# A change to a kernel

A Trainium2 kernel in Tile for eight cores. Each change is traced through the code before it is run; then its result is given, and at the end why.

## The inputs

From the reference program:

~~~python
kernel_name = 'mk_seq_preln_d2_jaxref_r8_5f078e'
~~~

The reference program's inputs, by name, type and shape, before any split over the cores:

~~~text
L0_attn_x: bfloat16 [4, 1024, 128]
L0_attn_Wq: bfloat16 [1024, 128]
L0_attn_Wk: bfloat16 [1024, 128]
L0_attn_Wv: bfloat16 [1024, 128]
L0_attn_Wo: bfloat16 [128, 1024]
L0_ffn_gate_w: bfloat16 [8, 128]
L0_ffn_gate_b: bfloat16 [8]
L0_ffn_expert_bias: bfloat16 [8]
L0_ffn_w1: bfloat16 [8, 128, 512]
L0_ffn_b1: bfloat16 [8, 512]
L0_ffn_w2: bfloat16 [8, 512, 128]
L0_ffn_b2: bfloat16 [8, 128]
L1_attn_wq: bfloat16 [128, 128]
L1_attn_w_down: bfloat16 [128, 64]
L1_attn_wk_up: bfloat16 [64, 128]
L1_attn_wv_up: bfloat16 [64, 128]
L1_attn_wo: bfloat16 [128, 128]
L1_ffn_gate_w: bfloat16 [8, 128]
L1_ffn_w1: bfloat16 [8, 128, 352]
L1_ffn_w2: bfloat16 [8, 352, 128]
L1_ffn_w3: bfloat16 [8, 128, 352]
L1_ffn_sw1: bfloat16 [128, 192]
L1_ffn_sw2: bfloat16 [192, 128]
L1_ffn_sw3: bfloat16 [128, 192]
~~~

## The kernel

This version passes the check below. Parts that the changes do not touch are left out, as marked.

~~~python
import math
import ml_dtypes
import numpy as np
import concourse.bass as bass
from concourse import mybir
from concourse.libnrt import (
    PhysicalAddress,
    get_dma_mask_from_physical,
    logical_to_physical_core_id,
)
BF = mybir.dt.bfloat16
F32 = mybir.dt.float32
ACTF = mybir.ActivationFunctionType
ALU = mybir.AluOpType
POOL = mybir.EngineType.Pool
ORDERED = {mybir.EngineType.PE, mybir.EngineType.DVE, mybir.EngineType.Activation, POOL}
P = 128
NBLK = 8
SB = 64
H0 = 16
DH0 = 64
CLAMP = 50.0
NE = 8
# ... lines 24 to 27 left out
EPS = 1e-5
NP = 4
def input_shard_spec():
    return {"L0_attn_x": (("core_a", "core_b"), None, None)}
# ... lines 32 to 40 left out
    row = np.arange(P) % 8
# ... lines 42 to 52 left out
    return ident, np.stack([m0, m1], 2), np.stack([cos, sin], 2), gm
def _route(arm, dst_rank):
    base = arm.logical - arm.logical % 8
    phys = logical_to_physical_core_id(base + dst_rank, arm.node_id_4 & 1, trn_type="TRN2")
    pa = PhysicalAddress.from_phys(phys)
    return pa, get_dma_mask_from_physical(arm.pa.phys, phys)
def _rows(j):
    a = [(2 * j + 1, 0, SB)] + [(kb, 0, P) for kb in range(2 * j, -1, -1)]
    n = {0: 2, 1: 4, 2: 3, 3: 4}[j]
    rows = [a[:n]] + ([a[n:]] if a[n:] else [])
    out = []
    for r in rows:
        o, row = 0, []
        for kb, _, w in r:
            row.append((kb, o, w))
            o += w
        out.append((row, o))
    return out
SENDS = [range(0, 2), range(2, 3), range(3, 4)]
class Tl:
    def __init__(self, key, make):
        self.key, self.make, self.t = key, make, None
        self.writer, self.readers, self.users, self.ready = None, [], [], 0.0
    def __getitem__(self, idx):
        return self.t[idx]
class Op:
    def __init__(self, i, engs, fn, reads, writes, label):
        self.i, self.engs, self.fn, self.reads, self.writes, self.label = i, engs, fn, reads, writes, label
        self.deps, self.succ, self.news = {}, [], []
        self.prio, self.start, self.end, self.eng = 0.0, None, None, None
        self.tail, self.extra = 0.0, {}
class Planner:
    CROSS, SAME = 0.22, 0.08
    def __init__(self, caps):
        self.ops, self.caps, self.held, self.group = [], caps, [], ""
    def op(self, engs, reads, writes, fn, after=(), tail=0.0, floor=0.0, label="", hold=0.0):
        o = Op(len(self.ops), engs, fn, reads, writes, label)
        o.tail, o.floor, o.boost, o.hold = tail, floor, self.group, hold
        for t in reads:
            o.floor = max(o.floor, t.ready)
            for w in t.writer or ():
                o.deps[w.i] = 0
        for t in writes:
            o.floor = max(o.floor, t.ready)
            if t.writer is None:
                t.writer = []
                o.news.append(t)
            for w in t.writer:
                o.deps[w.i] = 0
            for w in t.readers:
                if w is not o:
                    o.deps[w.i] = 0
        for a, lat in after:
            o.deps[a.i] = lat
        for t in writes:
            if t.readers:
                t.readers = []
            t.writer = t.writer + [o] if len(t.writer) < 64 else t.writer + [o]
        for t in reads:
            t.readers.append(o)
        for t in set(reads) | set(writes):
            t.users.append(o)
        self.ops.append(o)
        return o
    def plan(self, weight, boosts):
        ops = self.ops
        for o in ops:
            o.succ, o.start, o.end, o.eng = [], None, None, None
            for d in o.deps:
                ops[d].succ.append(o)
# ... lines 123 to 138 left out
        order = []
        def ready(o, e):
            t = o.floor
            for d, lat in o.deps.items():
                p = ops[d]
                t = max(t, p.end + max(lat, self.SAME if p.eng == e else self.CROSS))
            need = {}
            for n in o.news:
# ... lines 147 to 153 left out
        while avail:
# ... lines 155 to 175 left out
            avail.remove(o)
            o.start, o.eng, o.end = t, e, t + o.engs[e]
            free[e] = o.end
            if o.hold:
# ... lines 180 to 196 left out
        order.sort(key=lambda o: (o.start, o.i))
        return order
def kernel(tc, ins, outs):
    nc = tc.nc
    PE, DVE, ACT, GP, SP = nc.tensor, nc.vector, nc.scalar, nc.gpsimd, nc.sync
# ... lines 202 to 215 left out
    CAPS = {"S": 2, "m": 3, "po": 1, "pt": 9, "qm": 8, "qz": 4, "th": 3, "at": 4, "w": 4, "aT": 4, "x1": 3, "xb": 4, "xT": 8,
# ... lines 217 to 221 left out
    ):
# ... lines 223 to 225 left out
        def nm(s):
            uid[0] += 1
            return f"{s}{uid[0]}"
        def keep(shape, dt, s):
            return wp.tile(shape, dt, name=s)
        def perm(shape, dt, s, ready=0.0):
            t = Tl(None, None)
            t.t = keep(shape, dt, s)
            t.writer, t.ready = [], ready
            return t
        def tmp(tag, shape, dt):
            pool = psp if tag in ("S", "m", "po") else wk
            n = nm(tag)
            return Tl(tag, lambda: pool.tile(shape, dt, name=n, tag=tag, bufs=CAPS[tag]))
        def small(w, dt=F32):
            n = nm("st")
            tag = f"st{w}" + ("b" if dt is BF else "")
            return Tl(None, lambda: wk.tile([P, w], dt, name=n, tag=tag, bufs=12))
        def op(engs, reads, writes, fn, **k):
            return cur[0].op(engs, reads, writes, fn, **k)
        mm_t = lambda k, n: k * max(0.032, n * 0.00052)
        dve_t = lambda n: 0.07 + 0.00104 * n
        act_t = lambda n: 0.06 + 0.000833 * n
        def pe(reads, writes, fn, t, **k):
            return op({"PE": t}, reads, writes, fn, **k)
        def dve(reads, writes, fn, n, k=1, **kw):
            return op({"DVE": k * 0.07 + 0.00104 * n}, reads, writes, fn, **kw)
        def gp(reads, writes, fn, t, **k):
            return op({"GP": t}, reads, writes, fn, **k)
        def evac(reads, writes, dst, src, n, act=True, **k):
            o = op({"DVE": dve_t(n), "ACT": act_t(n)} if act else {"DVE": dve_t(n)}, reads, writes, None, **k)
            o.fn = lambda: (ACT.copy if o.eng == "ACT" else DVE.tensor_copy)(dst(), src())
            return o
        T0 = 8.0
        xk = [perm([P, 2 + 2 * n, P], BF, f"xk{n}", T0 + 0.7 * n) for n in (0, 2)]
        xv = x[0].rearrange("(j r i) d -> r i j d", r=2, i=SB)
        for t, js in zip(xk, (slice(0, 2), slice(2, 8))):
            for half, sel in ((0, par), (SB, oth)):
                SP.dma_start(out=t[half : half + SB], in_=xv[bass.ds(sel, 1), :, js].rearrange("r i j d -> (r i) j d"))
        idt = perm([P, P], BF, "idt", T0 - 2)
        ACT.dma_start(out=idt[:], in_=d_id[:, :])
        wnat = {}
        for k, n in enumerate(("Wq", "Wk", "Wv")):
            t = tmp("w", [P, 8, P], BF)
            t.t, t.writer, t.ready = t.make(), [], T0 - 1 + k
            pl.held.append(t)
            src = ins["L0_attn_" + n][:, :]
            ACT.dma_start(
                out=t[:], in_=src.rearrange("(p c) d -> p c d", c=8) if n == "Wv" else src.rearrange("(c p) d -> p c d", p=P)
            )
            wnat[n] = t
        msk = perm([P, 2, 2 * SB], BF, "msk", T0 + 8)
        SP.dma_start(out=msk[:].rearrange("p a b -> p (a b)"), in_=d_m[bass.ds(par, 1)].rearrange("r p f -> (r p) f"))
        won = tmp("w", [P, 8, P], BF)
        won.t, won.writer, won.ready = won.make(), [], T0 + 14
        pl.held.append(won)
        SP.dma_start(out=won[:].rearrange("p a b -> p (a b)"), in_=ins["L0_attn_Wo"][:, :])
        xo = perm([P, NP, P], BF, "xo", T0 + 15)
        xo_v = x[0].rearrange("(t b r i) d -> r b i t d", r=2, b=2, i=SB)
        for b in range(2):
            SP.dma_start(
                out=xo[SB * b : SB * b + SB],
                in_=xo_v[bass.ds(par, 1), b].rearrange("r i t d -> (r i) t d"),
            )
        LATE = T0 + 15
        ones2 = perm([P, P], BF, "ones2", LATE)
        grow = perm([P, 8], BF, "grow", LATE)
        b2n = perm([8, P], BF, "b2n", LATE)
        b1n = perm([32, P], BF, "b1n", LATE)
        gnat = perm([16, P], BF, "gnat", LATE)
        neghalf = perm([P, 2], F32, "neghalf")
        V1 = [perm([P, 2, H0, DH0 + 1], BF, f"V1_{j}") for j in range(NP)]
        V3 = [perm([P, 2, H0, 9], BF, f"V3_{j}") for j in range(NP)]
        latB = [perm([P, 2, 2, SB], BF, f"lat{j}") for j in range(NP)]
        gath = [keep([P, 4, 2, n, P], BF, f"ga{i}") for i, n in enumerate(map(len, SENDS))]
        fins = perm([P, NP, P], BF, "fin")
        finp = [Tl(None, None) for _ in range(NP)]
# ... lines 303 to 321 left out
        onec = perm([P, 1], F32, "onec")
        GP.memset(neghalf[:], -0.5)
        GP.memset(onec[:], 1.0)
        GP.memset(grow[:], 0.0)
        GP.memset(ones2[:], 0.0)
        GP.memset(ones2[32:64], 1.0)
        for t in mkts + cmat:
            GP.memset(t[:], 0.0)
        GP.memset(wdn[:, 64:P], 0.0)
        GP.memset(wku[64:P], 0.0)
        GP.memset(wvu[64:P], 0.0)
        for t in (fw1, fw3):
            GP.memset(t[:, :, FF1:FP1], 0.0)
        for t in (sw1, sw3):
            GP.memset(t[:, SH1:256], 0.0)
        GP.memset(fw2[96:P, :, 2], 0.0)
        GP.memset(sw2[64:P, 1], 0.0)
        for t in latB:
            GP.memset(t[:], 0.0)
        for t in V1:
            DVE.memset(t[:, :, :, DH0 : DH0 + 1], 1.0)
        for t in V3:
            DVE.memset(t[:, :, :, 8:9], 1.0)
        for t in gath:
            GP.memset(t[:], 0.0)
        SP.dma_start(out=gnat[0:8], in_=ins["L0_ffn_gate_w"][:, :])
        SP.dma_start(out=gnat[8:16], in_=ins["L1_ffn_gate_w"][:, :])
        SP.dma_start(out=grow[32:33, :], in_=ins["L0_ffn_gate_b"][:].unsqueeze(0))
        SP.dma_start(out=grow[33:34, :], in_=ins["L0_ffn_expert_bias"][:].unsqueeze(0))
        SP.dma_start(out=b2n[:], in_=ins["L0_ffn_b2"][:, :])
        SP.dma_start(out=b1n[:], in_=ins["L0_ffn_b1"][:, :].rearrange("e (c p) -> (e c) p", p=P))
        SP.dma_start(out=w1[:], in_=ins["L0_ffn_w1"][:, :, :].rearrange("e d f -> d e f"))
        SP.dma_start(out=w2[:], in_=ins["L0_ffn_w2"][:, :, :].rearrange("e (c p) d -> p e c d", p=P))
        SP.dma_start(out=wq1[:, 0], in_=ins["L1_attn_wq"][:, :])
        SP.dma_start(out=wdn[:, 0:64], in_=ins["L1_attn_w_down"][:, :])
        SP.dma_start(out=wku[0:64, 0], in_=ins["L1_attn_wk_up"][:, :])
        SP.dma_start(out=wvu[0:64], in_=ins["L1_attn_wv_up"][:, :])
        SP.dma_start(out=wo1[:], in_=ins["L1_attn_wo"][:, :])
        SP.dma_start(
            out=rope[:].rearrange("p a t r i -> p (a t r i)"),
            in_=d_cs[bass.ds(par, 1)].rearrange("r p f -> (r p) f"),
        )
        SP.dma_start(out=gmt[:], in_=d_gm[:, :])
        SP.dma_start(out=fw1[:, :, 0:FF1], in_=ins["L1_ffn_w1"][:, :, :].rearrange("e d f -> d e f"))
        SP.dma_start(out=fw3[:, :, 0:FF1], in_=ins["L1_ffn_w3"][:, :, :].rearrange("e d f -> d e f"))
        for c in range(2):
            SP.dma_start(out=fw2[:, :, c], in_=ins["L1_ffn_w2"][:, 128 * c : 128 * c + 128, :].rearrange("e f d -> f e d"))
        SP.dma_start(out=fw2[0:96, :, 2], in_=ins["L1_ffn_w2"][:, 256:352, :].rearrange("e f d -> f e d"))
        SP.dma_start(out=sw1[:, 0:SH1], in_=ins["L1_ffn_sw1"][:, :])
        SP.dma_start(out=sw3[:, 0:SH1], in_=ins["L1_ffn_sw3"][:, :])
        SP.dma_start(out=sw2[:, 0], in_=ins["L1_ffn_sw2"][0:128, :])
        SP.dma_start(out=sw2[0:64, 1], in_=ins["L1_ffn_sw2"][128:192, :])
        def layernorm(rd, src, n, dst_t, dst):
            mv, rs, ve = small(2 * n), small(n), small(n)
            s6 = [small(6) for _ in range(n)]
            def stats():
                for i in range(n):
                    DVE.bn_stats(s6[i][:], src(i))
                for i in range(n):
                    DVE.bn_aggr(mv[:, 2 * i : 2 * i + 2], s6[i][:])
                DVE.tensor_scalar(ve[:], mv[:].rearrange("p (a b) -> p a b", b=2)[:, :, 1], EPS, None, ALU.add)
            dve(rd, s6 + [mv, ve], stats, 128 * n, 2 * n + 4)
            gp([ve, neghalf], [rs], lambda: GP.tensor_tensor(rs[:], ve[:], neghalf[:, 0:n], ALU.pow), 0.5)
            def norm():
                for i in range(n):
                    DVE.tensor_scalar(dst(i), src(i), mv[:, 2 * i : 2 * i + 1], rs[:, i : i + 1], ALU.subtract, ALU.mult)
            dve(rd + [mv, rs], [dst_t], norm, 128 * n, 2 * n)
        def transposes(rd, srcs, dst_t, dst, act=True, view=lambda t: t):
            n = len(srcs)
            pt = tmp("m", [P, n * P], BF)
            def run():
                for i, s in enumerate(srcs):
                    PE.transpose(pt[:, P * i : P * i + P], s(), idt[:])
            pe(rd + [idt], [pt], run, mm_t(n, P))
            evac([pt], [dst_t], dst, lambda: view(pt[:]), n * P * 0.55, act)
        xn = [perm([P, 2, P], BF, f"xn{j}") for j in range(NP)]
        xnT = [perm([P, 2, P], BF, f"xnT{j}") for j in range(NP)]
        wT = {"Wv": perm([P, 1024], BF, "T_Wv")}
        M0 = [perm([P, 4, P], BF, f"M0_{f}") for f in range(4)]
        woT = perm([P, 8, P], BF, "woT")
        qm = [[tmp("qm", [P, 4, P], BF) for f in range(4)] for j in range(NP)]
        gT = perm([P, 16], BF, "gT")
        nb1 = perm([P, 32], F32, "nb1")
# ... lines 405 to 414 left out
        flag = perm([1, 1], mybir.dt.int32, "flag")
        chainops = {}
        def ln_x(j):
            xs = (lambda i: xk[0][:, i]) if j == 0 else (lambda i: xk[1][:, 2 * j - 2 + i])
            layernorm([xk[j > 0]], xs, 2, xn[j], lambda i: xn[j][:, i])
            transposes(
                [xn[j]], [(lambda i=i: xn[j][:, i]) for i in range(2)], xnT[j],
                lambda: xnT[j][:].rearrange("p a b -> p (a b)"),
            )
        def w_trans(n):
            transposes(
                [wnat[n]], [(lambda c=c: wnat[n][:, c]) for c in range(8)], wT[n],
                lambda: wT[n][:].rearrange("p (a c) -> p c a", c=8), view=lambda t: t.rearrange("p (c a) -> p c a", c=8),
            )
        def m_heads(f):
            pm = tmp("m", [P, 4, P], F32)
            def run():
                for k in range(4):
                    c, a = 4 * (f // 2) + k, f % 2
                    sl = slice(SB * a, SB * a + SB)
                    PE.matmul(
                        pm[:, k], wnat["Wq"][sl, c], wnat["Wk"][sl, c], start=True, stop=True, tile_position=(SB * a, 0)
                    )
            pe([wnat["Wq"], wnat["Wk"]], [pm], run, 0.4)
            evac([pm], [M0[f]], lambda: M0[f][:], lambda: pm[:], 512)
        def q_proj(j, f):
            pq = tmp("m", [P, 4, P], F32)
            def run():
                for k in range(4):
                    PE.matmul(pq[:, k], M0[f][:, k], xnT[j][:, :, 0:SB], start=True, stop=True)
            pe([M0[f], xnT[j]], [pq], run, mm_t(4, 128))
            evac([pq], [qm[j][f]], lambda: qm[j][f][:], lambda: pq[:], 512)
        def v_proj(j, k, fh):
            pv = tmp("m", [P, 512], F32)
            pe(
                [wT["Wv"], xnT[j]], [pv],
                lambda: PE.matmul(pv[:], xnT[j][:, k], wT["Wv"][:, 512 * fh : 512 * fh + 512], start=True, stop=True),
                mm_t(1, 512),
            )
            evac(
                [pv], [V1[j]], lambda: V1[j][:, k, 8 * fh : 8 * fh + 8, 0:DH0],
                lambda: pv[:].rearrange("p (h d) -> p h d", d=DH0), 512,
            )
        def projs(j):
            for f in range(2):
                q_proj(j, 2 * f)
                q_proj(j, 2 * f + 1)
                for k in range(2):
                    v_proj(j, k, f)
        last = {}
        def pv_mms(j, pts, a, rhs_of, o):
            rows = _rows(j)
            lst = [(ri, kb, off, w) for ri in reversed(range(len(rows))) for kb, off, w in reversed(rows[ri][0])]
            for n, (ri, kb, off, w) in enumerate(lst):
                c0 = SB + off - (P - w)
                PE.matmul(o, pts[ri][:, a, c0 : c0 + P], rhs_of(kb), start=(n == 0), stop=(n == len(lst) - 1))
        def row(j, ri, rd, mm, layer):
            row_, tot = _rows(j)[ri]
            ps = tmp("S", [P, 2, 512], F32)
            pt = tmp("pt", [P, 2, 576], BF)
            def run():
                ps.t = ps.t or ps.make()
                for kb, off, w in row_:
                    for a in range(2):
                        mm(ps[:, a, off : off + w], a, kb, P - w)
            prev = [(last[("S", layer)], 0)] if ("S", layer) in last else []
            last[("S", layer)] = pe(rd, [ps], run, mm_t(len(row_) * 2, P) - (0.05 if ri == 0 else 0.0), after=prev, label="S")
            if ri == 0:
                gp([], [pt], lambda: GP.memset(pt[:, :, 0:SB], 0.0), 0.14, after=[(last[("S", layer)], 0)])
            act_prev = [(last[("A", layer)], 0)] if ("A", layer) in last else []
            if layer == 0:
                th = tmp("th", [P, 2, 512], F32)
                last[("A", 0)] = op(
                    {"ACT": act_t(2 * tot)}, [ps], [th],
                    lambda: ACT.activation(th[:, :, 0:tot], ps[:, :, 0:tot], ACTF.Tanh, scale=DH0 ** -0.5 / CLAMP),
                    after=act_prev, label=f"tanh{j}",
                )
                op(
                    {"ACT": 0.04 + act_t(2 * tot)}, [th], [pt],
                    lambda: ACT.activation(pt[:, :, SB : SB + tot], th[:, :, 0:tot], ACTF.Exp, scale=CLAMP), label=f"exp{j}",
                )
            else:
                last[("A", 1)] = op(
                    {"ACT": act_t(2 * tot)}, [ps], [pt],
                    lambda: ACT.activation(pt[:, :, SB : SB + tot], ps[:, :, 0:tot], ACTF.Exp, scale=8.0 ** -0.5),
                    after=act_prev, label=f"exp1{j}",
                )
            if ri == 0:
                gp(
                    [msk], [pt],
                    lambda: GP.tensor_tensor(
                        pt[:, :, SB : 3 * SB], pt[:, :, SB : 3 * SB],
                        msk[:, layer : layer + 1, :].to_broadcast([P, 2, 2 * SB]), ALU.mult,
                    ), 0.63,
                )
            return pt
        def attn0(j):
            at = [tmp("at", [P, 512], BF) for _ in range(2)]
            ats[j] = at
            vs = [V1[i] for i in range(j + 1)]
            nkb = 2 * j + 2
            for c in range(8):
                def mm(o, a, kb, q0, c=c):
                    PE.matmul(
                        o, xnT[kb // 2][:, kb % 2], qm[j][2 * (c // 4) + a][:, c % 4, q0:P], start=True, stop=True,
                    )
                rd = [xnT[i] for i in range(j + 1)] + qm[j][2 * (c // 4) : 2 * (c // 4) + 2]
                pts = [row(j, ri, rd, mm, 0) for ri in range(len(_rows(j)))]
                po = tmp("po", [P, 2, DH0 + 1], F32)
                def pv(c=c, pts=pts, po=po):
                    for a in range(2):
                        pv_mms(j, pts, a, lambda kb: V1[kb // 2][:, kb % 2, 2 * c + a], po[:, a])
                pe(pts + vs, [po], pv, mm_t(2 * nkb, 65), label=f"pv{j}")
                rl = rls[0][j]
                a_ = at[c // 4]
                def ev(po=po, rl=rl, a_=a_, c=c):
                    rv = rl[:, 2 * c : 2 * c + 2]
                    DVE.reciprocal(rv, po[:, :, DH0 : DH0 + 1].rearrange("p a b -> p (a b)"))
                    DVE.tensor_tensor(
                        a_[:, P * (c % 4) : P * (c % 4) + P].rearrange("p (a d) -> p a d", a=2),
                        po[:, :, 0:DH0], rv.unsqueeze(2).to_broadcast([P, 2, DH0]), ALU.mult,
                    )
                dve([po], [rl, a_], ev, 130, 2.5)
        def attn1(j):
            at = perm([P, P], BF, f"at1_{j}")
            at1s[j] = at
            nkb = 2 * j + 2
            for g in range(4):
                res = []
                for u in range(2):
                    def mm(o, a, kb, q0, u=u, g=g):
                        h = 4 * g + 2 * u + a
                        PE.matmul(
                            o, k1T[kb // 2][:, kb % 2].rearrange("p a b -> p (a b)"), q1z[j][h // 8][:, h % 8, q0:P],
                            start=True, stop=True,
                        )
                    rd = [k1T[i] for i in range(j + 1)] + [q1z[j][g // 2]]
                    res.append([row(j, ri, rd, mm, 1) for ri in range(len(_rows(j)))])
                po = tmp("po", [P, 4, 9], F32)
                def pv(g=g, res=res, po=po):
                    for i in range(4):
                        h = 4 * g + i
                        pv_mms(j, res[i // 2], i % 2, lambda kb: V3[kb // 2][:, kb % 2, h], po[:, i])
                pe(sum(res, []) + [V3[i] for i in range(j + 1)], [po], pv, mm_t(4 * nkb, 9), label=f"pw{j}")
                rl = rls[1][j]
                def ev(g=g, po=po, rl=rl):
                    rv = rl[:, 4 * g : 4 * g + 4]
                    DVE.reciprocal(rv, po[:, :, 8:9].rearrange("p a b -> p (a b)"))
                    DVE.tensor_tensor(
                        at[:, 32 * g : 32 * g + 32].rearrange("p (i d) -> p i d", d=8), po[:, :, 0:8],
                        rv.unsqueeze(2).to_broadcast([P, 4, 8]), ALU.mult,
                    )
                dve([po], [rl, at], ev, 36, 2.5)
        def ln_T(src):
            xb, xT = tmp("xb", [P, P], BF), tmp("xT", [P, P], BF)
            layernorm([src], lambda i: src[:], 1, xb, lambda i: xb[:])
            transposes([xb], [lambda: xb[:]], xT, lambda: xT[:])
            return xT
        def proj0(j, xr=None):
            aT = [tmp("aT", [P, 4, P], BF) for _ in range(2)]
            for f in range(2):
                transposes(
                    [ats[j][f]], [(lambda c=c, f=f: ats[j][f][:, P * c : P * c + P]) for c in range(4)], aT[f],
                    lambda f=f: aT[f][:].rearrange("p a b -> p (a b)"),
                )
            pp = tmp("m", [P, P], F32)
            def run():
                for c in range(8):
                    PE.matmul(pp[:], aT[c // 4][:, c % 4], woT[:, c], start=(c == 0), stop=(c == 7))
            pe(aT + [woT], [pp], run, mm_t(8, P))
            x1 = tmp("x1", [P, P], F32)
            xi = xr or xo
            dve([pp, xi], [x1], lambda: DVE.tensor_tensor(x1[:], pp[:], xr[:] if xr else xo[:, j], ALU.add), 128)
            return x1
        def ffn0(j, x1, x2=None):
            xT = ln_T(x1)
            pg = tmp("m", [P, 8], F32)
            def gate():
                PE.matmul(pg[:], xT[:], gT[:, 0:8], start=True, stop=False)
                PE.matmul(pg[:], ones2[:], grow[:], start=False, stop=True)
            pe([xT, gT, ones2, grow], [pg], gate, 0.1)
            mx, mk, mb = small(8), small(8), small(8, BF)
            def top():
                DVE.max(mx[:], pg[:])
                DVE.tensor_scalar(mk[:], pg[:], mx[:, 0:1], None, ALU.is_ge)
                DVE.tensor_scalar(mb[:], pg[:], mx[:, 0:1], None, ALU.is_ge)
            dve([pg], [mx, mk, mb], top, 24, 5)
# ... lines 602 to 606 left out
            def bias():
                for k in range(2):
                    PE.matmul(py[:], mkt[:], cmat[k][:], start=(k == 0), stop=(k == 1))
# ... lines 610 to 613 left out
            for e in range(NE):
                ph = tmp("m", [P, 4, P], F32)
                h = tmp("h0", [P, 4, P], BF)
                def first(e=e, ph=ph):
                    for c in range(4):
                        PE.matmul(ph[:, c], w1[:, e, P * c : P * c + P], xT[:], start=True, stop=True)
                pe([w1, xT], [ph], first, mm_t(4, P), after=[(o, 0) for o in last.get("f0", [])[-2:-1]])
                dve(
# ... lines 622 to 627 left out
                def second(e=e, h=h, ye=ye):
                    for c in range(4):
                        PE.matmul(ye[:], h[:, c], w2[:, e, c], start=(c == 0), stop=(c == 3))
# ... lines 631 to 637 left out
            return x2
        def rope_apply(rd, dst_t, dst, pa, pb, cs, sn, n, dshape):
            t1, t2 = tmp("rt1", [P, 256], F32), tmp("rt2", [P, 256], F32)
            def run():
                DVE.tensor_tensor(dshape(t1[:, 0:n]), pa(), cs(), ALU.mult)
                DVE.tensor_tensor(dshape(t2[:, 0:n]), pb(), sn(), ALU.mult)
            dve(rd + [rope], [t1, t2], run, 2 * n, 2)
            gp([t1, t2], [dst_t], lambda: GP.tensor_tensor(dst(), t1[:, 0:n], t2[:, 0:n], ALU.add), 0.1 + 0.0023 * n)
        def q_rope(j, xT):
            pq = tmp("m", [P, 2, P], F32)
            def qmm():
                for k in range(2):
                    PE.matmul(pq[:, k], wq1[:, k], xT[:], start=True, stop=True)
            pe([wq1, xT], [pq], qmm, mm_t(2, P))
            qr = qrs[j] = qrs[j] if j in qrs else perm([P, P], BF, f"qr{j}")
# ... lines 653 to 658 left out
        def kv(j):
            lt = latB[j]
            pk = tmp("m", [P, 2, 2 * P], F32)
            def kmm():
                for k in range(2):
                    PE.matmul(pk[:, k], wku[:, k], lt[:].rearrange("p b r i -> p (b r i)"), start=True, stop=True)
            pe([wku, lt], [pk], kmm, mm_t(2, 256))
            tb = lambda k: rope[:, k, 2 * j : 2 * j + 2].rearrange("p b r i -> p (b r i)")
# ... lines 667 to 671 left out
            def vmm():
                for b in range(2):
                    PE.matmul(pv[:, b], lt[:, b].rearrange("p r i -> p (r i)"), wvu[:], start=True, stop=True)
            pe([wvu, lt], [pv], vmm, mm_t(2, P))
            evac(
# ... lines 677 to 679 left out
        def l1_local(j):
            x2 = x2s[j]
            xT = ln_T(x2)
            plt = tmp("m", [P, P], F32)
            pe([wdn, xT], [plt], lambda: PE.matmul(plt[:], wdn[:], xT[:], start=True, stop=True), 0.07)
            evac([plt], [snd[j]], lambda: snd[j][:], lambda: plt[0:64], 128)
            gp(
                [snd[j]], [latB[j]],
                lambda: GP.tensor_copy(latB[j][0:64, :, 0], snd[j][:].rearrange("p (b i) -> p b i", b=2)), 0.23,
            )
            ev = tmp("w", [P, 8, P], BF)
            box = {}
            def send():
                box["cm"] = tc.collective(replica_groups=groups, shared_outs=[ev[0:64]], sems=1, stream=f"x{j}")
                box["cc"] = box["cm"].__enter__()
                box["cc"].remote_dma_broadcast_einops(
                    ev[0:64], snd[j][:], remote_sem=box["cc"].sems[0], repeat="R p f -> S p R f"
                )
            def recv():
                box["cc"].wait_inc(box["cc"].sems[0], 16, acquire=[ev[0:64]])
                box["cm"].__exit__(None, None, None)
            pre = [(last["x"], 0)] if "x" in last else []
            so = gp([snd[j]], [ev], send, 0.3, after=pre)
            last["x"] = gp([ev], [ev], recv, 0.1, after=[(so, 3.2)])
            gp(
                [ev], [latB[j]],
                lambda: GP.tensor_copy(
                    latB[j][0:64, :, 1],
                    ev[0:64].rearrange("p (a c) (b i) -> p a c b i", c=2, b=2)[:, bass.ds(pair, 1), bass.ds(peer, 1)]
                    .rearrange("p a c b i -> p (a c b) i"),
                ), 0.4,
            )
            qr = q_rope(j, xT)
            for f in range(2):
                gp(
                    [qr, gmt], [q1z[j][f]],
                    lambda f=f: GP.tensor_tensor(
# ... lines 717 to 721 left out
        def ffn1(j):
            tail = j == NP - 1
            x2 = x2s[j]
            aT = tmp("qr", [P, P], BF)
            transposes([at1s[j]], [lambda: at1s[j][:]], aT, lambda: aT[:])
            pp = tmp("m", [P, P], F32)
            pe([aT, wo1], [pp], lambda: PE.matmul(pp[:], aT[:], wo1[:], start=True, stop=True), 0.07)
            x3 = tmp("x3", [P, P], F32)
            dve([pp, x2], [x3], lambda: DVE.tensor_tensor(x3[:], pp[:], x2[:], ALU.add), 128)
            xT = ln_T(x3)
            pg = tmp("m", [P, 8], F32)
            prev = [None]
            prev[0] = pe([xT, gT], [pg], lambda: PE.matmul(pg[:], xT[:], gT[:, 8:16], start=True, stop=True), 0.05)
            lg, mx, ngm, ex, sm, rs, tk, comb = (small(n) for n in (8, 8, 1, 8, 1, 1, 8, 8))
            def g1():
                DVE.tensor_copy(lg[:], pg[:])
                DVE.max(mx[:], lg[:])
                DVE.tensor_scalar(ngm[:], mx[:, 0:1], -1.0, None, ALU.mult)
# ... lines 740 to 744 left out
            def g2():
                DVE.reciprocal(rs[:], sm[:])
                DVE.scalar_tensor_tensor(tk[:], lg[:], mx[:, 1:2], ex[:], ALU.is_ge, ALU.mult)
                DVE.tensor_scalar(comb[:], tk[:], rs[:], 1.0 if tail else 0.5, ALU.mult, ALU.mult)
# ... lines 749 to 754 left out
            def emit(us):
                ph = tmp("m", [P, 2, 2, P], F32)
                def run():
                    for s in range(2):
                        for k, (e, c) in enumerate(us):
                            f = slice(P * c, P * c + P)
                            w = (sw1, sw3)[s][:, f] if e == NE else (fw1, fw3)[s][:, e, f]
                            PE.matmul(ph[:, s, k], w, xT[:], start=True, stop=True)
                pe([xT, fw1, fw3, sw1, sw3], [ph], run, mm_t(4, P), after=[(o, 0) for o in last.get(skey, [])[-2:-1]])
                t2, g = tmp("t2g", [P, 2, P], F32), tmp("g1", [P, 2, P], BF)
# ... lines 765 to 773 left out
                dve([t2, ph], [g], lambda: DVE.tensor_tensor(g[:], t2[:], ph[:, 1], ALU.mult), 256)
                for k, u in enumerate(us):
                    units[u] = (g, k)
            def out_of(e):
# ... lines 778 to 780 left out
                def run():
                    for c, (g, k) in enumerate(us):
                        PE.matmul(
                            py[:], g[:, k], sw2[:, c] if sh else fw2[:, e, c], start=(c == 0), stop=(c == nn(e) - 1)
                        )
# ... lines 786 to 788 left out
                def add():
                    DVE.scalar_tensor_tensor(
                        fin() if sh else acc[:], py[:], (1.0 if tail else 0.5) if sh else comb[:, e : e + 1],
                        x3[:] if e == 0 else acc[:], ALU.mult, ALU.add,
                    )
# ... lines 794 to 802 left out
        def small_weights():
            transposes([won], [(lambda c=c: won[:, c]) for c in range(8)], woT, lambda: woT[:].rearrange("p a b -> p (a b)"))
            pt = tmp("m", [P, 48], BF)
            def run():
                PE.transpose(pt[:, 0:16], gnat[:], idt[0:16, 0:16])
                PE.transpose(pt[:, 16:48], b1n[:], idt[0:32, 0:32])
            pe([gnat, b1n, idt], [pt], run, 0.1)
            b1T = perm([P, 32], F32, "b1T")
            def cp():
                DVE.tensor_copy(gT[:], pt[:, 0:16])
                DVE.tensor_copy(b1T[:], pt[:, 16:48])
                DVE.tensor_scalar(nb1[:], pt[:, 16:48], -1.0, None, ALU.mult)
            dve([pt], [gT, b1T, nb1], cp, 80, 3)
            gp([], [b1H], lambda: GP.memset(b1H[:], 0.0), 0.3)
            def sp():
                for e in range(NE):
                    GP.tensor_copy(b1H[:, e, :, e : e + 1], b1T[:, 4 * e : 4 * e + 4].unsqueeze(2))
            gp([b1T], [b1H], sp, 0.6)
            pc = tmp("m", [8, P], F32)
            def consts():
                for e in range(NE):
                    for c in range(4):
                        PE.matmul(pc[:], b1H[:, e, c], w2[:, e, c], start=(e + c == 0), stop=(e == NE - 1 and c == 3))
            pe([b1H, w2], [pc], consts, mm_t(32, P))
            cs = perm([8, P], F32, "cs")
            def split():
                DVE.tensor_tensor(cs[:], pc[:], b2n[:], ALU.add)
                DVE.tensor_copy(cmat[0][0:8], cs[:])
                DVE.tensor_tensor(cmat[1][0:8], cs[:], cmat[0][0:8], ALU.subtract)
            dve([pc, b2n], [cs] + cmat, split, 400, 3)
            def swap():
                for w in (wq1, wku):
                    pr = lambda k: w[:, k].rearrange("p (a b) -> p a b", b=2)
                    GP.tensor_copy(pr(1)[:, :, 0:1], pr(0)[:, :, 1:2])
                    GP.tensor_copy(pr(1)[:, :, 1:2], pr(0)[:, :, 0:1])
            gp([], [wq1, wku], swap, 0.8)
        def check():
            w = 2 * NP * 16
            ok, cnt, tot = small(w), perm([P, 2], F32, "cnt"), small(1)
            gp([], [cnt], lambda: GP.memset(cnt[:], 0.0), 0.1)
            def rng():
                v = rla[:].rearrange("p l a b -> p (l a b)")
                DVE.tensor_scalar(ok[:], v, 1e-30, None, ALU.is_ge)
                DVE.scalar_tensor_tensor(ok[:], v, 1e25, ok[:], ALU.is_le, ALU.mult)
                DVE.tensor_reduce(cnt[:, 0:1], ok[:], axis=mybir.AxisListType.X, op=ALU.add)
# ... lines 848 to 850 left out
            def send():
                box["cm"] = tc.collective(replica_groups=groups, shared_outs=[every[:]], sems=1, stream="ck")
                box["cc"] = box["cm"].__enter__()
                box["cc"].remote_dma_broadcast_einops(
                    every[:], cnt[:], remote_sem=box["cc"].sems[0], repeat="R p f -> S p R f"
                )
            def recv():
                box["cc"].wait_inc(box["cc"].sems[0], 16, acquire=[every[:]])
                box["cm"].__exit__(None, None, None)
            so = gp([cnt], [every], send, 0.3, after=[(last["x"], 0)])
            last["x"] = gp([every], [every], recv, 0.1, after=[(so, 3.2)])
            pl.group = "g2"
            dve([every], [tot], lambda: DVE.tensor_reduce(tot[:], every[:, :, 0], axis=mybir.AxisListType.X, op=ALU.add), 8)
            pc = tmp("m", [1, 1], F32)
            pe([tot, onec], [pc], lambda: PE.matmul(pc[:], tot[:], onec[:], start=True, stop=True), 0.1)
            dve([pc], [flag], lambda: DVE.tensor_scalar(flag[:], pc[:], 8.0 * P * w - 0.5, None, ALU.is_lt), 1)
        def allowed(sf, layer, side):
            tr = psp.tile([P, P], BF, name=nm("m"), tag="m", bufs=CAPS["m"])
            PE.transpose(tr[:], msk[:, layer], idt[:])
            ok = sf.tile([P, 2, P], F32, name=nm("ok"), tag="ok")
            neg = sf.tile([P, 2, P], F32, name=nm("neg"), tag="neg")
            GP.memset(ok[0:SB, 1], 0.0)
            GP.memset(ok[SB:P, 0], 1.0)
            for b in range(2):
                sl = slice(SB * b, SB * b + SB)
                if side == 0:
                    DVE.tensor_copy(ok[sl, b], tr[sl])
                else:
                    DVE.tensor_copy(ok[sl, b, SB:P], tr[sl, 0:SB])
                    DVE.tensor_scalar(ok[sl, b, 0:SB], tr[sl, SB:P], -1.0, 1.0, ALU.mult, ALU.add)
            DVE.tensor_scalar(neg[:], ok[:], -1.0, 1e30, ALU.add, ALU.mult)
            return ok, neg
        def safe_rows(sf, j, s, msks, scale, vs, dst):
            nk, d = 2 * j + 2, dst.shape[-1]
            w = P * nk
            for m, o in zip(msks, (ALU.mult, ALU.add)):
                DVE.tensor_tensor(s[:, w - 256 : w], s[:, w - 256 : w], m[:].rearrange("p a b -> p (a b)"), o)
            mx = sf.tile([P, 1], F32, name=nm("mx"), tag="mx")
            DVE.tensor_reduce(mx[:], s[:, 0:w], axis=mybir.AxisListType.X, op=ALU.max)
            nb = sf.tile([P, 1], F32, name=nm("nb"), tag="nb")
            DVE.tensor_scalar(nb[:], mx[:], -scale, None, ALU.mult)
            pb = wk.tile([P, 2, 576], BF, name=nm("pt"), tag="pt", bufs=CAPS["pt"])[:].rearrange("p a b -> p (a b)")
            ACT.activation(pb[:, 0:w], s[:, 0:w], ACTF.Exp, scale=scale, bias=nb[:])
            po = psp.tile([P, d + 1], F32, name=nm("po"), tag="po", bufs=CAPS["po"])
            for kb in range(nk):
                tp = psp.tile([P, P], BF, name=nm("m"), tag="m", bufs=CAPS["m"])
                PE.transpose(tp[:], pb[:, P * kb : P * kb + P], idt[:])
                pt = sf.tile([P, P], BF, name=nm("ptt"), tag="ptt")
                DVE.tensor_copy(pt[:], tp[:])
                PE.matmul(po[:], pt[:], vs(kb), start=(kb == 0), stop=(kb == nk - 1))
            rc = sf.tile([P, 1], F32, name=nm("rc"), tag="rc")
            DVE.reciprocal(rc[:], po[:, d : d + 1])
            DVE.tensor_scalar(dst, po[:, 0:d], rc[:], None, ALU.mult)
        def scores(sf, j, q, keys):
            ps = psp.tile([P, 2, 512], F32, name=nm("S"), tag="S", bufs=CAPS["S"])
            sv = ps[:].rearrange("p a b -> p (a b)")
            for i in range(j + 1):
                PE.matmul(sv[:, 256 * i : 256 * i + 256], q, keys(i), start=True, stop=True)
            ss = wk.tile([P, 2, 512], F32, name=nm("th"), tag="th", bufs=CAPS["th"])
            return sv, ss[:].rearrange("p a b -> p (a b)")
        def safe_attn0(sf, j, side):
            msks = allowed(sf, 0, side)
            at = [tmp("at", [P, 512], BF) for _ in range(2)]
            for t in at:
                t.t, t.writer = t.make(), []
            for f in range(4):
                pq = psp.tile([P, 4, P], F32, name=nm("m"), tag="m", bufs=CAPS["m"])
                for k in range(4):
                    PE.matmul(pq[:, k], M0[f][:, k], xnT[j][:, :, SB * side : SB * side + SB], start=True, stop=True)
                qt = sf.tile([P, 4, P], BF, name=nm("qt"), tag="qt")
                DVE.tensor_copy(qt[:], pq[:])
                for k in range(4):
                    h = 8 * (f // 2) + 2 * k + f % 2
                    sv, ss = scores(sf, j, qt[:, k], lambda i: xnT[i][:].rearrange("p a b -> p (a b)"))
                    w = 256 * (j + 1)
                    ACT.activation(ss[:, 0:w], sv[:, 0:w], ACTF.Tanh, scale=DH0 ** -0.5 / CLAMP)
                    safe_rows(
                        sf, j, ss, msks, CLAMP, lambda kb: V1[kb // 2][:, kb % 2, h],
                        at[h // 8][:, DH0 * (h % 8) : DH0 * (h % 8) + DH0],
                    )
            ats[j] = at
        def safe_attn1(sf, j):
            msks = allowed(sf, 1, 0)
            for h in range(H0):
                qz = sf.tile([P, P], BF, name=nm("qz"), tag="qz")
                DVE.tensor_tensor(qz[:], qrs[j][:], gmt[:, h : h + 1].to_broadcast([P, P]), ALU.mult)
                sv, ss = scores(sf, j, qz[:], lambda i: k1T[i][:].rearrange("p a b c -> p (a b c)"))
                w = 256 * (j + 1)
                DVE.tensor_copy(ss[:, 0:w], sv[:, 0:w])
                safe_rows(
                    sf, j, ss, msks, 8.0 ** -0.5, lambda kb: V3[kb // 2][:, kb % 2, h], at1s[j][:, 8 * h : 8 * h + 8]
                )
        def other_x(sf, j):
            px = psp.tile([P, P], F32, name=nm("m"), tag="m", bufs=CAPS["m"])
            for b in range(2):
                sh = sf.tile([P, P], BF, name=nm("sh"), tag="sh")
                GP.memset(sh[:], 0.0)
                DVE.tensor_copy(sh[:, SB * b : SB * b + SB], idt[:, SB:P])
                PE.matmul(px[:], sh[:], xk[0][:, b] if j == 0 else xk[1][:, 2 * j - 2 + b], start=(b == 0), stop=(b == 1))
            t = tmp("x1", [P, P], F32)
            t.t, t.writer = t.make(), []
            DVE.tensor_copy(t[:], px[:])
            return t
        def latents(j, side, x2):
            xT = ln_T(x2)
            plt = tmp("m", [P, P], F32)
            pe([wdn, xT], [plt], lambda: PE.matmul(plt[:], wdn[:], xT[:], start=True, stop=True), 0.07)
            dve(
                [plt], [latB[j]],
                lambda: DVE.tensor_copy(latB[j][0:64, :, side], plt[0:64].rearrange("p (b i) -> p b i", b=2)), 128,
            )
            if side == 0:
                q_rope(j, xT)
        def now(f, *args):
            cur[0] = Planner(CAPS)
            res = f(*args)
            for o in cur[0].ops:
                o.eng = list(o.engs)[0]
                for t in o.news:
                    if t.t is None and t.make is not None:
                        t.t = t.make()
                o.fn()
            cur[0] = pl
            return res
# ... lines 975 to 1012 left out
        def store(ga, parts, engs):
            for p in parts:
                for h in range(2):
                    engs[h % len(engs)].dma_start(out=ov[p][:, :, h], in_=ga[:, :, h, p - parts[0]])
        def part(group, f, *args):
            pl.group = group
            return f(*args)
        BOOSTS = {
# ... lines 1021 to 1025 left out
        for f in range(4):
            part("first", m_heads, f)
        part("first", w_trans, "Wv")
        part("first", projs, 0)
        part("misc", small_weights)
# ... lines 1031 to 1043 left out
        splits = []
        for n, ps in enumerate(SENDS[:-1]):
            pl.group = f"g1{n}"
            splits.append(gp([finp[p] for p in ps], [Tl(None, None)], None, 1.2, after=[(last["x"], 0)]))
            last["x"] = splits[-1]
        order = pl.plan({"ACT": 0.0, "PE": 0.3, "DVE": 0.2, "GP": 0.5}, BOOSTS)
        def emit_all(os):
            with tc.manual_schedule(engines=ORDERED):
                for o in os:
                    for t in o.news:
                        if t.t is None and t.make is not None:
                            t.t = t.make()
                    o.fn()
        at0 = 0
        for n, sp in enumerate(splits):
            at = order.index(sp)
            emit_all(order[at0:at])
            gather(gath[n], SENDS[n], f"g{n}")
            store(gath[n], SENDS[n], [SP])
            at0 = at + 1
        emit_all(order[at0:])
        bad = nc.values_load(flag[:], min_val=0, max_val=1)
# ... lines 1066 to 1074 left out
~~~

## The check

Each version is built for the chip and then run in the instruction-level simulator with its race detector on. The run must end, and the outputs must be finite and agree with the reference within bounds. A version can fail by a data race, a semaphore race, a deadlock, NaN or inf, wrong values, a read of memory that it has not written, or a refusal by the build. The simulator fills memory that was never written with NaN and refuses most reads of bytes that still belong to an earlier tile. Tile gives a tile its slot at its first write; tiles of one tag take their slots in the order in which the code first writes them, while other ready work may be reordered; a deadlock over slots is found when the kernel is built.

## Change 1, to the kernel above

~~~diff
--- before.py
+++ after.py
@@ -259,9 +259,10 @@
         T0 = 8.0
         xk = [perm([P, 2 + 2 * n, P], BF, f"xk{n}", T0 + 0.7 * n) for n in (0, 2)]
         xv = x[0].rearrange("(j r i) d -> r i j d", r=2, i=SB)
-        for t, js in zip(xk, (slice(0, 2), slice(2, 8))):
+        def load_x(t, js):
             for half, sel in ((0, par), (SB, oth)):
                 SP.dma_start(out=t[half : half + SB], in_=xv[bass.ds(sel, 1), :, js].rearrange("r i j d -> (r i) j d"))
+        load_x(xk[0], slice(0, 2))
         idt = perm([P, P], BF, "idt", T0 - 2)
         ACT.dma_start(out=idt[:], in_=d_id[:, :])
         wnat = {}
@@ -270,10 +271,14 @@
             t.t, t.writer, t.ready = t.make(), [], T0 - 1 + k
             pl.held.append(t)
             src = ins["L0_attn_" + n][:, :]
-            ACT.dma_start(
-                out=t[:], in_=src.rearrange("(p c) d -> p c d", c=8) if n == "Wv" else src.rearrange("(c p) d -> p c d", p=P)
-            )
+            if n == "Wv":
+                SP.dma_start(out=t[:], in_=src.rearrange("(p c) d -> p c d", c=8))
+            else:
+                ACT.dma_start(
+                    out=t[:].rearrange("p (a c) d -> p a (c d)", c=2), in_=src.rearrange("(a p c) d -> p a (c d)", p=P, c=2)
+                )
             wnat[n] = t
+        load_x(xk[1], slice(2, 8))
         msk = perm([P, 2, 2 * SB], BF, "msk", T0 + 8)
         SP.dma_start(out=msk[:].rearrange("p a b -> p (a b)"), in_=d_m[bass.ds(par, 1)].rearrange("r p f -> (r p) f"))
         won = tmp("w", [P, 8, P], BF)
@@ -343,7 +348,7 @@
         for t in V3:
             DVE.memset(t[:, :, :, 8:9], 1.0)
         for t in gath:
-            GP.memset(t[:], 0.0)
+            DVE.memset(t[:], 0.0)
         SP.dma_start(out=gnat[0:8], in_=ins["L0_ffn_gate_w"][:, :])
         SP.dma_start(out=gnat[8:16], in_=ins["L1_ffn_gate_w"][:, :])
         SP.dma_start(out=grow[32:33, :], in_=ins["L0_ffn_gate_b"][:].unsqueeze(0))
@@ -381,7 +386,8 @@
                     DVE.bn_aggr(mv[:, 2 * i : 2 * i + 2], s6[i][:])
                 DVE.tensor_scalar(ve[:], mv[:].rearrange("p (a b) -> p a b", b=2)[:, :, 1], EPS, None, ALU.add)
             dve(rd, s6 + [mv, ve], stats, 128 * n, 2 * n + 4)
-            gp([ve, neghalf], [rs], lambda: GP.tensor_tensor(rs[:], ve[:], neghalf[:, 0:n], ALU.pow), 0.5)
+            o = op({"GP": 0.5, "DVE": 0.08}, [ve, neghalf], [rs], None)
+            o.fn = lambda: (GP if o.eng == "GP" else DVE).tensor_tensor(rs[:], ve[:], neghalf[:, 0:n], ALU.pow)
             def norm():
                 for i in range(n):
                     DVE.tensor_scalar(dst(i), src(i), mv[:, 2 * i : 2 * i + 1], rs[:, i : i + 1], ALU.subtract, ALU.mult)
@@ -431,10 +437,12 @@
             def run():
                 for k in range(4):
                     c, a = 4 * (f // 2) + k, f % 2
-                    sl = slice(SB * a, SB * a + SB)
-                    PE.matmul(
-                        pm[:, k], wnat["Wq"][sl, c], wnat["Wk"][sl, c], start=True, stop=True, tile_position=(SB * a, 0)
-                    )
+                    g = 32 * ((2 * c + a) % 4)
+                    for i in range(2):
+                        PE.matmul(
+                            pm[:, k], wnat["Wq"][g : g + 32, 2 * (c // 2) + i], wnat["Wk"][g : g + 32, 2 * (c // 2) + i],
+                            start=(i == 0), stop=(i == 1), tile_position=(g, 0),
+                        )
             pe([wnat["Wq"], wnat["Wk"]], [pm], run, 0.4)
             evac([pm], [M0[f]], lambda: M0[f][:], lambda: pm[:], 512)
         def q_proj(j, f):
~~~

### Trace

1. The hunks in order.
   - Hunk 1: the loop loading `xk` becomes `load_x(t, js)`, called for `xk[0]` only at this point.
   - Hunk 2: `Wv` moves from the ACT queue to SP. `Wq` and `Wk` stay on ACT with a new row layout in the `[P, 8, P]` tiles of tag `w`. `xk[1]` loads after them.
   - Hunk 3: the three `gath` tiles are zeroed by DVE instead of GP.
   - Hunk 4: the pow in `layernorm` may run on GP or DVE.
   - Hunk 5: `m_heads` replaces each K=64 matmul by two accumulating K=32 matmuls at row position `g`, into the same `pm` of tag `m`.

2. Hunk 1. `zip(xk, (slice(0, 2), slice(2, 8)))` paired `xk[0]` (2 blocks) with 0:2 and `xk[1]` (6 blocks) with 2:8. The two calls `load_x(xk[0], slice(0, 2))` and `load_x(xk[1], slice(2, 8))` give the same pairs. Both halves, partitions 0–63 and 64–127, are written in each call. `xv` and `par` are bound before the first call. Both calls come before the planned operations are emitted, so every byte of `xk` has a writer ahead of `ln_x`.

3. Hunk 2, slots. Tag `w` has 4 buffers. First writes come in the order `Wq`, `Wk`, `Wv`, `won`, as before; `load_x(xk[1], ...)` touches a permanent tile. The four fit, and `pl.held` receives them in the same order.

4. Hunk 2, layout. `"(a p c) d -> p a (c d)"` with p=128, c=2 and 1024 rows gives a=4. Row r = 256a + 2p + c. The destination view `"p (a c) d -> p a (c d)"` is [128, 4, 256], the same shape. So `wnat[p, 2a + c]` holds row 256a + 2p + c, with 512 contiguous bytes per run. Dimension 0 remains the partition on the SBUF side. `Wv` keeps its `(p c)` form, which `w_trans("Wv")` expects.

5. Does `m_heads` address the right rows? Head h = 2c + a owns rows 64h to 64h+63.
   - h=0 (c=0, a=0): block 0, p = 0–31, both c values; code: g=0, slices 0 and 1.
   - h=3 (c=1, a=1): row 192 = 2·96, p = 96–127; code: g = 32·(3%4) = 96, slices 0 and 1.
   - h=6 (c=3, a=0): row 384 = 256 + 128, p = 64–95; code: g = 64, slices 2 and 3.
   - h=15 (c=7, a=1): row 960 = 768 + 192, p = 96–127; code: g = 96, slices 6 and 7.

   The 64 rows of each head are the 32 partitions times two slices, and Wq and Wk share the permutation. The sum over i is therefore the former product; indices close.

6. Is accumulation sound in sequence? `pm` is [P, 4, P] F32, 4·128·4 = 2048 bytes, one whole bank. For each k, i=0 starts and i=1 adds. The start of k+1 clears the bank's written bits, but the group of k has issued both matmuls and is never extended again. The Trainium skill's PSUM page says only bits are cleared, not data. The bits do no harm if the writes happen in issue order.

7. Are the row tiles concurrent within that bank? In the old text, `sl` and `tile_position=(SB * a, 0)` depend on `a = f % 2` only. One call of `m_heads` thus used a single row tile for all four k: 0 for even f, 64 for odd f. In the new text g depends on c also.
   - f=0, a=0: c = 0, 1, 2, 3 gives g = 0, 64, 0, 64.
   - f=1, a=1: g = 32, 96, 32, 96.
   - f=2, c = 4..7: g = 0, 64, 0, 64.
   - f=3: g = 32, 96, 32, 96.

   Every `pm` bank is now written by two different row tiles, alternating with k.

8. What orders the k=0 pair (g=0) before the k=1 pair (g=64)? Both are on PE with no operation between them: `run()` issues all eight back to back. They write columns 0–127 and 128–255 of one bank, all four quadrants, since M = 128. The Trainium skill's PSUM page states that different row tiles cannot access the same bank at the same time, that software must synchronise them, and that two such TensorE writes into one bank × quadrant raise the collision error. Disjoint columns give no protection.

9. Does Tile insert the order? Two TensorE instructions in one bank get queue order only, which is stated as enough except across row tiles; the advice there is to give each row tile its own PSUM tile. Here `pm = tmp("m", [P, 4, P], F32)` is a single tile for both. The TensorE page says matmuls of different row groups run concurrently, starting about 4 ns apart and completing in issue order. Ordered completion does not stop their PSUM writes from overlapping. No wait closes this; the suspicion stands for all four f.

10. Are the operands otherwise legal? Both start at partition g, tile position (g, 0) with g in {0, 32, 64, 96}, K = 32, N = 128, output from partition 0. These match the permitted start partitions.

11. Hunk 3. Every `gath` byte is zeroed by a DVE `memset` on SBUF in place of the GP one. It is issued at the same program point, ahead of `gather`. `gather` is partly left out, and nothing printed depends on the engine.

12. Hunk 4. `o = op({"GP": 0.5, "DVE": 0.08}, ...)` sets `fn` afterwards, as `evac` does. `plan` sets `o.eng` before emission, and `now` takes the first key, GP. `ve` and `neghalf[:, 0:n]` are [P, n] F32 from partition 0, same quadrant; n is at most 2, within `neghalf`'s width. The Vector page demands a wait for a same-engine read after write, and Tile generates semaphores for `ve` to `rs` to `norm`. The Trainium skill does not say whether DVE takes `pow`; that is a minor doubt for the build.

13. Weighing. Layout, slots, moved loads and the memset close. The fault found is in `m_heads`: matmuls at g=0 and g=64 (and at 32 and 96) write one PSUM bank with nothing ordering them, in every call and on every schedule. The forecast is a PSUM bank conflict reported as a data race. The remaining uncertainty is whether the detector treats successive PE row tiles as unordered; if it does not, the values come out right.

Verdict before the run: it fails with a data race (chance of passing: 32 in 100).

### Result

The version failed with a data race.

~~~text
concourse.bass_interp.WorkerRaceCondition: Worker process crashed during simulation: 1 (exit code 1), 2 (exit code 1), 3 (exit code 1), 4 (exit code 1), 5 (exit code 1), 6 (exit code 1), 7 (exit code 1), 8 (exit code 1)
Worker 1 raised bass_rust.PsumBankConflict: PSUM bank conflict (core 0): PE WRITE(m35_283) and the earlier PE WRITE(m35_283) both use PSUM bank 0, partitions 0-31, and nothing orders them: the earlier instruction is PE instruction #4 and engine PE is only synchronized with PE instructions through #0. PSUM collision: two Tensor Engine matmuls from different row tiles (stationary operands at SBUF partitions 0 and 64, tiling mode 32x128) write the same PSUM bank quadrant (partitions 0-127 and 0-127) without ordering. The PE array runs different row tiles of one tiling mode concurrently; on trn2 t [cut]
Prior Instruction I-285 :  PE Matmult out=[dt.float32@m35_283_set:[[512, 128], [1, 128]]] in=[dt.bfloat16@w2_115_set+128:[[1024, 32], [1, 128]], dt.bfloat16@w1_113_set+128:[[1024, 32], [1, 128]]] start_tensor_calc=False stop_tensor_calc=True tile_size=(32, 128) tile_position=(0, 0) ldweights=False  layer=timed_kernel
Current Instruction I-286 :  PE Matmult out=[dt.float32@m35_283_set+128:[[512, 128], [1, 128]]] in=[dt.bfloat16@w2_115_set+65536:[[1024, 32], [1, 128]], dt.bfloat16@w1_113_set+65536:[[1024, 32], [1, 128]]] start_tensor_calc=True stop_tensor_calc=False tile_size=(32, 128) tile_position=(64, 0) ldweights=False  layer=timed_kernel
Prior Instruction Traceback:
File "kernel.py", line 1068, in kernel
emit_all(order[at0:at])
File "kernel.py", line 1064, in emit_all
o.fn()
File "kernel.py", line 442, in run
PE.matmul(
~~~

## Trying a fix

Steps 7 to 9 found this fault. I-285 closes k=0 at tile_position (0, 0) and I-286 opens k=1 at (64, 0), both into bank 0 through m35_283. Each pm needs heads of one g, with the evacuation restoring the layout of M0.

~~~diff
--- before.py
+++ after.py
@@ -437,13 +437,18 @@
             def run():
                 for k in range(4):
-                    c, a = 4 * (f // 2) + k, f % 2
-                    g = 32 * ((2 * c + a) % 4)
+                    g = 32 * f
                     for i in range(2):
                         PE.matmul(
-                            pm[:, k], wnat["Wq"][g : g + 32, 2 * (c // 2) + i], wnat["Wk"][g : g + 32, 2 * (c // 2) + i],
+                            pm[:, k], wnat["Wq"][g : g + 32, 2 * k + i], wnat["Wk"][g : g + 32, 2 * k + i],
                             start=(i == 0), stop=(i == 1), tile_position=(g, 0),
                         )
             pe([wnat["Wq"], wnat["Wk"]], [pm], run, 0.4)
-            evac([pm], [M0[f]], lambda: M0[f][:], lambda: pm[:], 512)
+            o = op({"DVE": 0.07 + dve_t(512), "ACT": 0.06 + act_t(512)}, [pm], M0[f % 2 :: 2], None)
+            def spread():
+                for b in range(2):
+                    (ACT.copy if o.eng == "ACT" else DVE.tensor_copy)(
+                        M0[2 * b + f % 2][:].rearrange("p (k r) d -> p k r d", r=2)[:, :, f // 2], pm[:, 2 * b : 2 * b + 2]
+                    )
+            o.fn = spread
         def q_proj(j, f):
             pq = tmp("m", [P, 4, P], F32)
~~~

Call f now computes heads f + 4k, all at g = 32f, so a pm bank sees one row tile. Head f + 4k goes to M0[2(k//2) + f%2], slot 2(k%2) + f//2, which is where q_proj and attn0 look. Both copies stay on one engine, and no tile is added. What remains is a changed plan order, DVE pow and the memsets of gath, which the first fault may have hidden; these weigh moderately. Chance of passing: 84 in 100.

The patched version stopped with an error in the simulator.

~~~text
concourse.bass_interp.WorkerFailure: Worker process crashed during simulation: 1 (exit code 1), 2 (exit code 1), 3 (exit code 1), 4 (exit code 1), 5 (exit code 1), 6 (exit code 1), 7 (exit code 1), 8 (exit code 1)
Worker 1 raised NotImplementedError: DVE TensorTensor wait:S[Pool_88]>=1 out=[dt.float32@st30_312_set:[[2, 128], [1, 2]]] in=[dt.float32@st31_277_set:[[2, 128], [1, 2]], dt.float32@neghalf_133_set:[[2, 128], [1, 2]]] op=AluOpType.pow  update:S[DVE_88]++1 layer=timed_kernel: pow has no VectorE implementation on trn2 (neuron-cc rejects it); use GpSimd
(The other workers' errors are in this exception's `raised`, and on stderr.)
~~~

### A second try, on top of the first

The first try's row tile fault is not reported any more; the run now stops at a second fault that it hid. The message names a DVE TensorTensor with op pow, output st30_312 and inputs st31_277 and neghalf_133, and says that pow has no VectorE implementation on trn2. That is rs, ve and neghalf[:, 0:n] with n = 2 in layernorm, as the two-column shapes show. The change gave this operation the choice {"GP": 0.5, "DVE": 0.08}; plan put it on DVE, and o.fn then called DVE.tensor_tensor with ALU.pow. The build accepted it, but the simulator did not. Step 12 had the doubt. The repair has to keep pow on GP, as the message advises, so that line alone goes back. No other printed line computes a pow.

~~~diff
--- before.py
+++ after.py
@@ -387,6 +387,5 @@
                 DVE.tensor_scalar(ve[:], mv[:].rearrange("p (a b) -> p a b", b=2)[:, :, 1], EPS, None, ALU.add)
             dve(rd, s6 + [mv, ve], stats, 128 * n, 2 * n + 4)
-            o = op({"GP": 0.5, "DVE": 0.08}, [ve, neghalf], [rs], None)
-            o.fn = lambda: (GP if o.eng == "GP" else DVE).tensor_tensor(rs[:], ve[:], neghalf[:, 0:n], ALU.pow)
+            gp([ve, neghalf], [rs], lambda: GP.tensor_tensor(rs[:], ve[:], neghalf[:, 0:n], ALU.pow), 0.5)
             def norm():
                 for i in range(n):
~~~

Every pow runs on GP again, in the form that the passing kernel used, and Tile orders ve, rs and norm across the engines. The planned order changes once more, but towards the passing kernel's. The loads, the gath memsets on DVE and the regrouped m_heads stay. A fault later in the run could still be hidden, since neither run reached the outputs; no printed line points to one. Chance of passing: 90 in 100.

The patched version passed the check.

The run confirms the two repairs together; the patched version was not run on a chip. It cures both faults: each `pm` has one row tile, and the one printed pow, that of `layernorm`, runs on GP. It gives up the DVE choice for pow. It also makes each `M0` tile wait for two `m_heads` calls, so `q_proj(0, 0)` needs f=0 and f=2. The moved loads, the Wq/Wk layout and the `gath` memsets passed only along with the rest.

## Why change 1 failed

The rule for the first fault is in the PSUM page of the Trainium skill and in the message: different row tiles of one tiling mode may not write one bank quadrant unordered, and queue order on TensorE does not order them. Before the change the row position depended on `a = f % 2` alone, so one `pm` never met two.

The second fault has its own rule, which the simulator states: VectorE has no pow on trn2, and neuron-cc rejects one. Naming an engine in the dictionary that `op` receives lets `plan` choose it, so each engine named there must be able to execute the operation. Before the change `gp(...)` offered GP alone.

The row tile fault would show on a chip as well: the PSUM page measures error 1004 for such writes at 4 or more fp32 columns, and here each matmul writes 128.

The trace in hindsight. The forecast of a data race was right. Steps 7 to 9 decided it, and they hold: step 7 ran g over k, and steps 8 and 9 supplied the rule. The result settles step 13's doubt about the detector, which does treat successive PE row tiles as unordered.

Step 12 called `pow` on DVE a minor doubt for the build. It was a second fault: the build went through, and the simulator refused the instruction once the first fault was gone. Step 13 therefore named only one of two faults, and its closing words, that the values come out right if the detector lets the row tiles pass, were too hopeful. Step 11 is inexact where it calls `gather` partly left out: only its call is printed, and its definition not at all. The patched version passed with the row positions fixed per `pm` and pow back on GP.

To carry over. When a change splits matmuls over row positions, list the row position of every matmul that writes one PSUM tile; two different positions of one tiling mode in one bank quadrant need an ordering or separate PSUM tiles, disjoint columns notwithstanding. When a change lets a planner choose among engines, check that each engine offered implements the operation.
